# A change to a kernel

A Trainium2 kernel in raw Bass. Each change is traced through the code before it is run; then its result is given, and at the end why.

## The inputs

The reference program's inputs, by name, type and shape:

~~~text
x: float32 [8, 256, 128]
ctx_1024: float32 [8, 512, 128]
L0_attn_Wq: float32 [128, 128]
L0_attn_bq: float32 [128]
L0_attn_Wk: float32 [128, 128]
L0_attn_bk: float32 [128]
L0_attn_Wv: float32 [128, 128]
L0_attn_bv: float32 [128]
L0_attn_Wo: float32 [128, 128]
L0_attn_bo: float32 [128]
L0_xattn_Wq: float32 [128, 128]
L0_xattn_bq: float32 [128]
L0_xattn_Wk: float32 [128, 128]
L0_xattn_bk: float32 [128]
L0_xattn_Wv: float32 [128, 128]
L0_xattn_bv: float32 [128]
L0_xattn_Wo: float32 [128, 128]
L0_xattn_bo: float32 [128]
L0_ffn_router_w: float32 [8, 128]
L0_ffn_gate_w: float32 [8, 352, 128]
L0_ffn_up_w: float32 [8, 352, 128]
L0_ffn_down_w: float32 [8, 128, 352]
~~~

## The kernel

This version passes the check below. Parts that the changes do not touch are left out, as marked.

~~~python
# ... lines 1 to 3 stand in the diff
F32 = mybir.dt.float32
F32R = mybir.dt.float32r
BF16 = mybir.dt.bfloat16
I32 = mybir.dt.int32
U32 = mybir.dt.uint32
ALU = mybir.AluOpType
ACT = mybir.ActivationFunctionType
AX = mybir.AxisListType
P = 128
LN_EPS = 1e-5
H, E = 16, 8
G, J = 4, 4
NP = 3
PIECES_OF_ROWS = ((0, 0), (1, 0), (2, 0), (0, 1), (1, 1), (2, 1), (0, 2), (1, 2))
U = H // 2
SCALE = 1.0 / float(E) ** 0.5
CEILING = 30.0
CH = 16
END = ("y2", "x2T", "lg", "ct")
PROJ = ("q2", "k2", "v2", "nq", "nk")
SELF = ("qk1", "v1", "s1", "p1T", "y1", "x1T")
TURN = ("T0", "T1", "aT")
SLOTS = {0: (("q2", "Y"), ("k2", "X")), 1: (("qk1", "Y"), ("T0", "X"), ("T1", "Y")), 2: (("aT", "X"), ("worst", "Y")),
# ... lines 27 to 34 stand in the diff
def parts(i, B):
    return ((END if 1 <= i <= B else ()) + (PROJ if 0 <= i + 1 < B else ()) + (SELF if 0 <= i + 2 < B else ())
            + (TURN if i == B else ()) + (("worst",) if i == B else ())
# ... lines 38 to 50 stand in the diff
        return
    eng.compute_val(count)
    eng.wait_ge(w["sem"], w["n"])
    eng.wait_ge(sem, count)
def routing_buffers(sb, QT, NE):
    r = {n: sb(n, [P, QT, NE]) for n in ("rank", "position", "mine")}
    r["chosen"] = sb("chosen", [P, QT, NE], BF16)
    r.update({n: sb(n, [P, QT]) for n in ("top", "first", "slot_f")})
# ... lines 59 to 61 left out
    QT, NE = r["rank"].shape[1:]
    link(V.tensor_reduce(r["top"][:], logits, AX.X, ALU.max))
    for n in range(QT):
        last = V.scalar_tensor_tensor(r["rank"][:, n], logits[:, n], r["top"][:, n:n + 1], route["rank"], ALU.is_equal, ALU.mult)
    link(last)
    link(V.tensor_reduce(r["first"][:], r["rank"][:], AX.X, ALU.max))
    return V.tensor_tensor(r["chosen"][:], r["rank"][:], r["first"][:].unsqueeze(2).broadcast_to([P, QT, NE]), ALU.is_equal)
def count_chosen(mm, bank, r, w):
    NE = r["rank"].shape[2]
    first, second = r["chosen"][:, 0], r["chosen"][:, 1]
# ... lines 72 to 78 left out
    QT, NE = r["rank"].shape[1:]
# ... lines 80 to 110 left out
    link(V.tensor_tensor(r["before"][:], r["tiles"][:], r["ends"][:], ALU.subtract))
# ... lines 112 to 117 left out
def fill_up(eng, w, experts_, tiles, filled_up):
    NE, NT = w["list"]["over"].shape[1:]
    for e in experts_:
        start = e * (NT + 1) * P
        row = eng.value_load(w["list"]["next_slot"][0:1, e:e + 1], min_val=start, max_val=start + (NT + 1 - tiles) * P)
        eng.dma_start(w["slots"][bass.ds(row, tiles * P)].rearrange("(n p) c -> p n c", p=P),
                      w["empty"][:].unsqueeze(1).broadcast_to([P, tiles, w["empty"].shape[1]])).then_inc(filled_up, 16)
ROUTE_LINKS = 7
def attention(nc, ctx, w, io):
    B, S, D = io["x"].shape
# ... lines 128 to 143 stand in the diff
    v1 = sb("v1", [P, QT, D])
    negmax1 = sb("negmax1", [P, QT])
    shift1 = sb("shift1", [P, QT])
    p1 = sb("p1", [P, QT, S])
    sum1 = sb("sum1", [P, QT])
    rsum1 = sb("rsum1", [P, QT])
    p1T = sb("p1T", [P, QT, S])
    bv_cols = sb("bv_cols", [P, P])
    wvo = sb("wvo", [P, 2, D])
# ... lines 153 to 155 left out
    ve1 = sb("ve1", [P, QT])
    rstd1 = sb("rstd1", [P, QT])
    x1 = sb("x1", [P, QT, D])
    ctxb = sb("ctxb", [P, SC])
    qsplit = sb("qsplit", [P, NP, S], BF16)
    ksplit = sb("ksplit", [P, NP, SC], BF16)
    qrest = sb("qrest", [P, S])
    krest = sb("krest", [P, SC])
    sq = sb("sq", [P, S], BF16)
    sk = sb("sk", [P, SC], BF16)
    kst = sb("kst", [P, 2, U, SC], BF16)
    qst = sb("qst", [P, 2, 2, U, S], BF16)
    vaug = sb("vaug", [P, 2, KT, H, 32])
# ... lines 169 to 174 left out
    att_rows = sb("att_rows", [P, QT, E, H])
# ... lines 176 to 182 left out
    x2T = sb("x2T", [P, S])
    half = sb("half", [P, QT])
# ... lines 185 to 187 left out
    qd = nc.dram_tensor("q_parts", [NP, P, S], BF16).ap()
    step_of_numbers = sb("step_of_numbers", [P, QT, 4], I32)
    od = nc.dram_tensor("outputs_and_sums", [P, G, S], F32).ap()
    psS = ctx.enter_context(nc.psum_tensor("psS", [P, 2, J * S], F32))
# ... lines 192 to 201 stand in the diff
        sem(n) for n in ("tokens_ready", "routed", "chosen_ready", "slots_ready"))
    next_ready, listed, filled_up = sem("next_slots_ready"), sem("listed"), sem("filled_up")
    half_set, rden_rows_ready = sem("half_set"), sem("rden_rows_ready")
    negmax_ready, shift_ready, rsum_ready = sem("negmax_ready"), sem("shift_ready"), sem("rsum_ready")
    t1_ready, st1_ready, mv1_ready, ve1_ready, x1_ready = (
        sem(n) for n in ("t1_ready", "st1_ready", "mv1_ready", "ve1_ready", "x1_ready"))
    t2_ready, st2_ready, mv2_ready, ve2_ready, x2_ready = (
# ... lines 209 to 215 stand in the diff
    prod = sb("norm_products", [P, B])
    worst = sb("worst", [P, 1])
    worst_all = sb("worst_all", [1, 1])
    sq_ready, sk_ready = sem("sq_ready"), sem("sk_ready")
    heads_ready, vaug_cleared = sem("heads_ready"), sem("vaug_cleared")
    qd_in, kst_in, qst_in, qst_cleared = (sem(n) for n in ("qd_in", "kst_in", "qst_in", "qst_cleared"))
    ROWS = len(PIECES_OF_ROWS)
# ... lines 223 to 245 stand in the diff
                load_rows(i + 3)
            if i == B:
                sp.wait_ge(next_ready, 1)
                fill_up(sp, w, range(NE // 2), QT + 1, filled_up)
            if "attended" in steps:
                sp.wait_ge(o_taken, 2 * i)
# ... lines 252 to 261 stand in the diff
                    sp.wait_ge(aT_ready, i - 1)
# ... lines 263 to 293 stand in the diff
        def mm_whole(out_, l, r, start=True, stop=True, **k):
# ... lines 295 to 302 left out
        def step(name, i, p):
# ... lines 304 to 329 stand in the diff
                for kt in range(QT):
                    for n in range(QT):
# ... lines 332 to 338 stand in the diff
            elif name == "x1T":
                pe.wait_ge(x1_ready, i + 3)
# ... lines 341 to 349 stand in the diff
                for n in range(KT):
                    last = mm(bank[:, n * D:(n + 1) * D], ctxb[:, n * P:(n + 1) * P], w["wv2"][:])
            elif name == "nq":
                if i == -1:
                    pe.wait_ge(heads_ready, 1)
                pe.wait_ge(sq_ready, i + 2)
                last = mm(bank[:, 0:S], w["heads"][:], sq[:])
            elif name == "nk":
                pe.wait_ge(sk_ready, i + 2)
# ... lines 359 to 367 left out
            elif name == "ct":
                pe.wait_ge(chosen_ready, i)
                last = count_chosen(mm, bank, r, w)
            elif name in ("T0", "T1"):
                n = int(name == "T1")
                pe.wait_ge(o_taken, 2 * i)
# ... lines 374 to 390 stand in the diff
                pe.wait_ge(kst_in, KST_IN * (i + 1))
                pe.wait_ge(qst_in, QST_IN * (i + 1))
            if c >= 2 or i > 0:
                pe.wait_ge(probs_ready, CH * i + c - 1)
            for jj in range(J // 2):
                u = J // 2 * g + jj
                for n in range(P // 32):
                    last = mm_whole(psS[32 * n:32 * n + 32, c % 2, jj * 2 * S:(jj + 1) * 2 * S],
                              kst[:, p, u, kt * P + 32 * n:kt * P + 32 * n + 32], qst[:, p, :, u, :], tile_position=(0, 32 * n))
            last.then_inc(scores_done, 1)
# ... lines 401 to 409 left out
        def one(i, p, steps):
            cross = 0 <= i < B
            for c in range(CH):
                if cross and c + 1 < CH:
                    scores(i, p, c + 1)
                if cross and c == CH - 1 and "k2" in steps:
                    scores(i + 1, 1 - p, 0)
                for name, _ in SLOTS.get(c, ()):
                    if name in steps:
# ... lines 419 to 431 stand in the diff
                if cross:
                    act.wait_ge(scores_done, CH * i + c + 1)
                    if c >= NP2 or i > 0:
                        act.wait_ge(pv_done, CH * i + c + 1 - NP2)
# ... lines 436 to 460 stand in the diff
        fill_up(act, w, range(NE // 2, NE), QT + 1, filled_up)
    @block.vector
# ... lines 463 to 477 stand in the diff
                last = V.bn_stats(st[:, n, :], src[:, n, :])
            last.then_inc(st_ready, 1)
            wait_apart(dve, w, st_ready, count)
# ... lines 481 to 483 left out
            dve.wait_ge(mv_ready, count)
            V.tensor_scalar(ve[:], mv[:, :, 1], LN_EPS, None, ALU.add).then_inc(ve_ready, 1)
        def outputs(half, count):
            dve.wait_ge(pv_done, count)
            V.tensor_copy(oS[:, 2 * half:2 * half + 2], psO[:, 2 * half:2 * half + 2]).then_inc(o_taken, 1)
        def step(name, i, p):
            if name == "k2":
                if i >= 0:
                    dve.wait_ge(kst_in, KST_IN * (i + 1))
                    dve.wait_ge(sk_ready, i + 1)
                split("k2", i, ksplit, krest, SC, w["bcol"][:, 3:4], khigh_ready)
            elif name == "q2":
                if i >= 0:
                    dve.wait_ge(qd_in, QD_IN * (i + 1))
                    dve.wait_ge(sq_ready, i + 1)
                split("q2", i, qsplit, qrest, S, w["bcol"][:, 2:3], qhigh_ready)
            elif name == "v2":
# ... lines 501 to 518 stand in the diff
                bank = read(name, i)
                V.tensor_reduce(negmax1[:], bank[:].rearrange("p (t k) -> p t k", t=QT), AX.X, ALU.max,
                                negate=True).then_inc(negmax_ready, 1)
# ... lines 522 to 536 stand in the diff
                dve.wait_ge(rsum_ready, i + 3)
                for n in range(QT):
                    last = V.scalar_tensor_tensor(t1[:, n, :], bank[:, n * D:(n + 1) * D], rsum1[:, n:n + 1], xb[:, n, :],
# ... lines 540 to 546 stand in the diff
                n = int(name == "T1")
# ... lines 548 to 564 stand in the diff
                links = [0 if name == "lg" else 3]
                def link(ins):
                    links[0] += 1
                    ins.then_inc(routed, 1)
                    dve.wait_ge(routed, ROUTE_LINKS * (i - 1) + links[0])
# ... lines 570 to 581 stand in the diff
            elif name == "attended":
# ... lines 583 to 585 left out
                V.tensor_tensor(aT[:], oT[:, 0], rden[:], ALU.mult).then_inc(aT_ready, 1)
            elif name == "x1":
                dve.wait_ge(rstd1_ready, i + 3)
                if i > -2:
                    dve.wait_ge(x1b_ready, i + 2)
                for n in range(QT):
                    last = V.tensor_scalar(x1[:, n, :], t1[:, n, :], mv1[:, n, 0:1], rstd1[:, n:n + 1], ALU.subtract, ALU.mult)
                last.then_inc(x1_ready, 1)
# ... lines 594 to 604 left out
            elif name == "outputs1":
                outputs(1, CH * i)
                if i == B:
                    V.tensor_tensor(prod[:], w["qnorm"][:], w["knorm"][:], ALU.mult).then_inc(norms_ready, 1)
# ... lines 609 to 615 stand in the diff
            for name in DVE_ORDER:
                if name in steps:
                    step(name, i, p)
        dve.wait_ge(w["sem"], w["n"])
        dve.wait_ge(w["first_in"], 16 * len(w["first_loads"]))
        V.tensor_scalar(bv_cols[:], w["route_consts"]["ones"], w["bcol"][:, 4:5], None, ALU.mult).then_inc(bv_ready, 1)
        V.tensor_copy(w["heads"][:], w["same_head"]).then_inc(heads_ready, 1)
# ... lines 623 to 628 stand in the diff
            steps[0] += 1
            ins.then_inc(listed, 1)
            dve.wait_ge(listed, steps[0])
        list_tiles(V, link, w)
# ... lines 633 to 661 stand in the diff
            if "y2" in steps:
# ... lines 663 to 672 stand in the diff
            pool.wait_ge(x2_ready, i)
            for n in range(QT):
                Q.indirect_dma_start(out=w["slots"], out_offset=bass.IndirectOffsetOnAxis(ap=r["slot"][:, n:n + 1], axis=0),
                                     in_=x2s[:, n, :], in_offset=None).then_inc(w["scattered"], 16)
        def x1b_of(b):
            return w["x1b"][:, bass.ds(b, 1)].rearrange("p b t d -> p (b t) d")
        Q.memset(half[:], -0.5).then_inc(half_set, 1)
        Q.memset(qst[:].rearrange("p b h u s -> p (b h u s)").bitcast(F32), 0.0).then_inc(qst_cleared, 1)
        Q.memset(vaug[:, :, :, :, 2 * E:32], 0.0).then_inc(vaug_cleared, 1)
        Q.memset(vaug[:, :, :, :, E:2 * E], 1.0).then_inc(vaug_cleared, 1)
        Q.memset(w["empty"][:, 0:D], 0.0).then_inc(w["empty_ready"], 1)
        Q.iota(w["empty"][:, D:D + 4].bitcast(I32), [[0, 4]], base=B * S, channel_multiplier=1).then_inc(w["empty_ready"], 1)
        numbers = x2s[:, :, D:D + 4].bitcast(I32)
# ... lines 686 to 691 stand in the diff
def exact_attention(nc, ctx, w, io):
    B, S, D = io["x"].shape
    SC = io["ctxT"].shape[1] // B
    QT, KT = S // P, SC // P
    CHUNKS, MAXIMA = G * KT, H * QT
    def sb(name, shape, dt=F32):
        return ctx.enter_context(nc.sbuf_tensor(name, shape, dt))
    def sem(name):
        return w["whole"].enter_context(nc.semaphore("e_" + name))
    ctxb = sb("e_ctxb", [P, SC])
    qsplit = sb("e_qsplit", [P, 2, S], F32R)
    ksplit = sb("e_ksplit", [P, 2, SC], F32R)
    kst = sb("e_kst", [P, G, SC], F32R)
    qst = sb("e_qst", [P, G, J, S], F32R)
    vaug = sb("e_vaug", [P, KT, H, 32])
# ... lines 707 to 723 left out
    x2T = sb("e_x2T", [P, S])
    half = sb("e_half", [P, QT])
    qd = nc.dram_tensor("e_q_parts", [2, P, S], F32).ap()
# ... lines 727 to 729 left out
    psO = ctx.enter_context(nc.psum_tensor("e_psO", [P, G, S], F32))
    psX = ctx.enter_context(nc.psum_tensor("e_psX", [P, 512], F32))
    psY = ctx.enter_context(nc.psum_tensor("e_psY", [P, 512], F32))
    vaug_cleared, start = sem("vaug_cleared"), sem("batch_may_start")
    names = ("q2", "k2", "v2", "mT", "T0", "T1", "aT", "y2", "x2T", "lg", "ct")
    done = {n: sem(n + "_done") for n in names}
    took = {n: sem(n + "_taken") for n in names}
    ctx_in, kd_in, qd_in, md_in = sem("ctx_in"), sem("k_parts_out"), sem("q_parts_out"), sem("m_parts_out")
    kst_in, qst_in, mst_in = sem("kst_in"), sem("qst_in"), sem("m_rows_in")
    max_done, max_taken, scores_done, probs_ready, pv_done = (
        sem(n) for n in ("max_scores_done", "maximum_taken", "scores_done", "probs_ready", "pv_done"))
    o_taken, ve2_ready, rstd2_ready, x2_ready, step_done = (
        sem(n) for n in ("o_taken", "ve2_ready", "rstd2_ready", "x2_ready", "dve_step_done"))
# ... lines 743 to 747 left out
    def for_batches(eng, one, prepare=lambda: None, finish=lambda: None):
        eng.wait_ge(w["decided"], 1)
        flag = eng.value_load(w["unbounded"][0:1, 0:1], min_val=0, max_val=1)
        with eng.If(flag > 0):
            eng.drain().then_inc(entered, 1)
            eng.wait_ge(entered, ENGINES)
            prepare()
            with eng.Fori(0, B) as b:
                eng.wait_ge(start, b + CLEARED)
                one(b)
            eng.wait_ge(start, B + CLEARED)
            finish()
            eng.drain().then_inc(left, 1)
            eng.wait_ge(left, ENGINES)
# ... lines 762 to 765 left out
    def _(sp):
# ... lines 767 to 793 left out
        for_batches(sp, one, finish=finish)
    @block.tensor
    def _(pe):
        def mm(out_, l, r, start_=True, stop=True, **k):
            return nc.tensor.matmul(out_, l, r, start=start_, stop=stop, **k)
# ... lines 799 to 858 left out
    def _(act):
# ... lines 860 to 867 left out
    def _(dve):
        V = nc.vector
# ... lines 870 to 874 left out
        def one(b):
# ... lines 876 to 880 left out
            def read(name, bank):
                dve.wait_ge(done[name], b + 1)
                return bank
# ... lines 884 to 890 left out
            V.tensor_tensor(vaug[:, :, :, 0:E], read("v2", psX)[:].rearrange("p (t h e) -> p t h e", t=KT, h=H),
                            w["bv2"][:].rearrange("p (h e) -> p h e", h=H).unsqueeze(1).broadcast_to([P, KT, H, E]),
                            ALU.add).then_inc(took["v2"], 1)
# ... lines 894 to 903 left out
            for n, (name, bank) in enumerate((("T0", psX), ("T1", psY))):
                T = read(name, bank)[:].rearrange("p (h c) -> p h c", c=32)
# ... lines 906 to 922 left out
            V.tensor_copy(x2T[:], read("x2T", psX)[:, 0:S]).then_inc(took["x2T"], 1)
# ... lines 924 to 939 left out
    def _(pool):
        Q = nc.gpsimd
# ... lines 942 to 959 left out
def experts_buffers(nc, ctx, w, NS, D, F):
    FC = w["down"].shape[2]
    def sb(name, shape, dt=F32):
        return ctx.enter_context(nc.sbuf_tensor(name, shape, dt))
# ... lines 964 to 967 left out
def experts(nc, ctx, w, io):
    out = io["out"].rearrange("b s d -> (b s) d")
    NTOK, D = out.shape
    NT, NE, F = NTOK // P, w["gu"].shape[1], w["gu"].shape[2] // 2
# ... lines 972 to 974 left out
    def sem(name):
        return w["whole"].enter_context(nc.semaphore("x_" + name))
# ... lines 977 to 981 left out
    psY = ctx.enter_context(nc.psum_tensor("psYs", [P, 2, 512], F32))
    psX = ctx.enter_context(nc.psum_tensor("psXs", [P, 512], F32))
# ... lines 984 to 990 left out
        sem(n) for n in ("st3_ready", "mv3_ready", "ve3_ready", "rstd3_ready", "y3_ready"))
# ... lines 992 to 995 left out
    def _(dve):
        V = nc.vector
# ... lines 998 to 1026 left out
    def _(pe):
        def mm(out_, l, r, start=True, stop=True):
            return nc.tensor.matmul(out_, l, r, start=start, stop=stop)
        which = [pe.alloc_register(f"expert_of_tile{n}") for n in range(3)]
# ... lines 1031 to 1079 left out
    def _(act):
# ... lines 1081 to 1112 left out
        Q = nc.gpsimd
# ... lines 1114 to 1127 left out
def decoder_layer(nc, x, xT, ctxT, first_weights, weights, bias_rows, gate_up, down, out):
    B, S, D = x.shape
    NT = B * S // P
    NE, F = down.shape[0], down.shape[1]
    NS = NT + NE - 1
    io = {"x": x, "xT": xT, "ctxT": ctxT, "out": out}
    with ExitStack() as whole:
        def sb(name, shape, dt=F32):
            return whole.enter_context(nc.sbuf_tensor(name, shape, dt))
# ... lines 1137 to 1153 left out
        w["qnorm"], w["knorm"] = sb("qnorm", [P, B]), sb("knorm", [P, B])
        w["x1b"] = sb("x1b", [P, B, S // P, D])
        w["x1T"] = sb("x1T", [P, B, S])
# ... lines 1157 to 1174 left out
        w["background"] += [(w["down"][0:F - whole_tiles, :, F // P, :], down[:, whole_tiles:, :].rearrange("e k n -> k e n")),
                            (w["slots"][NE * (NT + 1) * P:], w["empty"][:])]
        w["sem"] = whole.enter_context(nc.semaphore("weights_in"))
        w["background_in"] = whole.enter_context(nc.semaphore("background_in"))
        w["empty_ready"] = whole.enter_context(nc.semaphore("empty_ready"))
# ... lines 1180 to 1189 left out
def _laid_out(x, ctx_1024, **inputs):
    import numpy as np
    plain = np.ascontiguousarray
    B, S, D = x.shape
    NE, F, _ = inputs["L0_ffn_gate_w"].shape
# ... lines 1195 to 1202 left out
    half, element, pair = p // U % 2, p // H, p % U
# ... lines 1204 to 1237 left out
~~~

## The check

Each version is built for the chip and then run in the instruction-level simulator with its race detector on. The run must end, and the outputs must be finite and agree with the reference within bounds. A version can fail by a data race, a semaphore race, a deadlock, NaN or inf, wrong values, a read of memory that it has not written, or a refusal by the build. The simulator fills memory that was never written with NaN and refuses most reads of bytes that still belong to an earlier tile.

## Change 1, to the kernel above

~~~diff
--- before.py
+++ after.py
@@ -1,3 +1,4 @@
+import itertools
 from contextlib import ExitStack
 import concourse.bass as bass
 from concourse import mybir
@@ -27,8 +28,12 @@
          3: (("s1", "Y"), ("v2", "X")), 5: (("v1", "Y"), ("p1T", "X")), 7: (("y2", "Y"),), 8: (("y1", "X"),), 10: (("x2T", "X"),),
          11: (("nq", "Y"),), 12: (("lg", "X"),), 13: (("nk", "Y"),), 14: (("ct", "X"),), 15: (("x1T", "Y"),)}
 ORDER = tuple(s for n in range(CH) for s in SLOTS.get(n, ()))
-BANK = dict(ORDER)
 SLOT = {step: n for n, steps in SLOTS.items() for step, _ in steps}
+OPENING = (("qk1", -2, "Y"), ("k2", -1, "X"), ("s1", -2, "Y"), ("v2", -1, "X"), ("qk1", -1, "Z"), ("p1T", -2, "X"), ("v1", -2, "Y"),
+           ("y1", -2, "X"), ("s1", -1, "Y"), ("x1T", -2, "X"), ("q2", -1, "X"), ("p1T", -1, "X"), ("v1", -1, "Y"), ("y1", -1, "X"),
+           ("nk", -1, "Y"), ("nq", -1, "X"), ("x1T", -1, "Y"))
+DVE_OPENING = (("k2", -1), ("s1", -2), ("v2", -1), ("p1T", -2), ("v1", -2), ("y1", -2), ("y1_statistics", -2), ("s1", -1), ("x1", -2),
+               ("x1T", -2), ("q2", -1), ("p1T", -1), ("v1", -1), ("y1", -1), ("y1_statistics", -1), ("nk", -1), ("nq", -1), ("x1", -1), ("x1T", -1))
 EXP_BEFORE = {"qk1": 2, "s1": 4}
 DVE_ORDER = ("outputs1", "T0", "T1", "aT", "worst", "q2", "k2", "s1", "v2", "attended", "v1", "p1T", "y2", "y2_statistics", "y1", "x2", "outputs0",
              "x2T", "y1_statistics", "nq", "lg", "x1", "nk", "ct", "x1T")
@@ -38,13 +43,12 @@
             + (("attended",) if 1 <= i < B else ()) + (("outputs0",) if 0 <= i < B else ()) + (("outputs1",) if 1 <= i <= B else ())
             + (("x1", "y1_statistics") if 0 <= i + 2 < B else ()) + (("x2", "y2_statistics") if 1 <= i <= B else ()))
 def fill_numbers(B):
-    at, count = {}, {"X": 0, "Y": 0}
-    for i in range(-2, B + 1):
-        for step, bank in ORDER:
-            if step in parts(i, B):
-                count[bank] += 1
-                at[step, i] = count[bank]
-    return at
+    at, bank_of, count = {}, {}, {"X": 0, "Y": 0, "Z": 0}
+    rounds = [(step, i, bank) for i in range(B + 1) for step, bank in ORDER if step in parts(i, B)]
+    for step, i, bank in OPENING + tuple(rounds):
+        count[bank] += 1
+        at[step, i], bank_of[step, i] = count[bank], bank
+    return at, bank_of
 def wait_apart(eng, w, sem, count):
     if isinstance(count, int):
         eng.wait_ge(sem, count)
@@ -128,16 +132,14 @@
     SC = io["ctxT"].shape[1] // B
     QT, KT = S // P, SC // P
     x_t = io["x"].rearrange("b (t p) d -> b p t d", p=P)
-    at = fill_numbers(B)
-    def number(step, i, back=0):
-        return at[step, i - back]
+    at, bank_of = fill_numbers(B)
     def x1T_of(b):
         return w["x1T"][:, bass.ds(b, 1)].rearrange("p b s -> p (b s)")
     def sb(name, shape, dt=F32):
         return ctx.enter_context(nc.sbuf_tensor(name, shape, dt))
     def sem(name):
         return w["whole"].enter_context(nc.semaphore(name))
-    xTb = sb("xTb", [P, S])
+    xTb = sb("xTb", [P, 2, S])
     xrow = sb("xrow", [P, QT, D])
     xb = sb("xb", [P, QT, D])
     qkT1 = sb("qkT1", [P, 2, S])
@@ -192,10 +194,15 @@
     psO = ctx.enter_context(nc.psum_tensor("psO", [P, G, S], F32))
     psX = ctx.enter_context(nc.psum_tensor("psX", [P, 512], F32))
     psY = ctx.enter_context(nc.psum_tensor("psY", [P, 512], F32))
-    ps = {"X": psX, "Y": psY}
-    filled = {"X": sem("X_filled"), "Y": sem("Y_filled")}
-    taken = {"X": sem("X_taken"), "Y": sem("Y_taken")}
-    xT_in, xrow_in, ctx_in = sem("xT_in"), sem("xrow_in"), sem("ctx_in")
+    ps = {"X": psX, "Y": psY, "Z": psO[:, 2:4].rearrange("p g s -> p (g s)")}
+    filled = {bank: sem(bank + "_filled") for bank in ps}
+    taken = {bank: sem(bank + "_taken") for bank in ps}
+    def filled_by(step, i):
+        return filled[bank_of[step, i]], at[step, i]
+    def taken_from(step, i):
+        return taken[bank_of[step, i]], at[step, i]
+    xT_in = [sem("xT_in0"), sem("xT_in1")]
+    xrow_in, ctx_in = sem("xrow_in"), sem("ctx_in")
     xb_ready, rstd1_ready, x1b_ready, rstd2_ready = (
         sem(n) for n in ("xb_ready", "rstd1_ready", "x1b_ready", "rstd2_ready"))
     tokens_ready, routed, chosen_ready, slots_ready = (
@@ -209,7 +216,7 @@
         sem(n) for n in ("t2_ready", "st2_ready", "mv2_ready", "ve2_ready", "x2_ready"))
     qhigh_ready, khigh_ready, rden_ready = sem("qhigh_ready"), sem("khigh_ready"), sem("rden_ready")
     qmid_ready, kmid_ready, qlow_ready, klow_ready = (sem(n) for n in ("qmid_ready", "kmid_ready", "qlow_ready", "klow_ready"))
-    w["banks_taken"] = [(taken[bank], max(n for (step, _), n in at.items() if BANK[step] == bank)) for bank in ("X", "Y")]
+    w["banks_taken"] = [(taken[bank], max(n for (step, i), n in at.items() if bank_of[step, i] == bank)) for bank in ("X", "Y")]
     o_out, att_in, aT_ready = sem("outputs_out"), sem("outputs_in"), sem("aT_ready")
     bv_ready, wvo_done, wvo_ready = sem("bv_cols_ready"), sem("wvo_done"), sem("wvo_ready")
     norms_ready, worst_ready, worst_all_ready = sem("norm_products_ready"), sem("worst_ready"), sem("worst_of_all_ready")
@@ -223,23 +230,55 @@
     QD_IN, QST_IN, KST_IN = 16, 6 * 16, ROWS * 16
     scores_done, probs_ready, pv_done, o_taken = (sem(n) for n in ("scores_done", "probs_ready", "pv_done", "o_taken"))
     block = w["block"]
+    def load_q(eng, i, q, halves):
+        eng.wait_ge(qd_in, QD_IN * (i + 2))
+        for first in range(0, ROWS, NP):
+            n = min(NP, ROWS - first)
+            for half in halves:
+                eng.dma_start(qst[16 * first + half:16 * (first + n):2, q, half].rearrange("p u s -> p (u s)"),
+                              qd[0:n].rearrange("n (e h u) s -> h (n e) (u s)", h=2, u=U)[half]).then_inc(qst_in, 16)
     def rounds(eng, one):
-        for i in range(-2, B + 1):
+        for i in range(B + 1):
             one(i, i % 2, parts(i, B))
     @block.sync
     def _(sp):
         for dst, src in w["first_loads"]:
             sp.dma_start(dst, src).then_inc(w["first_in"], 16)
-        load_x = lambda b: sp.dma_start(xTb[:], io["xT"][:, bass.ds(b * S, S)]).then_inc(xT_in, 16)
+        load_x = lambda b: sp.dma_start(xTb[:, b % 2], io["xT"][:, bass.ds(b * S, S)]).then_inc(xT_in[b % 2], 16)
         load_rows = lambda b: sp.dma_start(xrow[:], x_t[bass.ds(b, 1)].rearrange("b p t d -> p (b t) d")).then_inc(xrow_in, 16)
         load_ctx = lambda b: sp.dma_start(ctxb[:], io["ctxT"][:, bass.ds(b * SC, SC)]).then_inc(ctx_in, 16)
+        def load_next_x(i):
+            if i + 4 < B:
+                sp.wait_ge(*filled_by("v1", i))
+                load_x(i + 4)
+        def store_q(i):
+            sp.wait_ge(qlow_ready, i + 2)
+            sp.dma_start(qd.rearrange("n p s -> p n s"), qsplit[:]).then_inc(qd_in, 16)
+        def move_k(i, q):
+            sp.wait_ge(klow_ready, i + 2)
+            for n, (_, piece) in enumerate(PIECES_OF_ROWS):
+                sp.dma_start(kst[16 * n:16 * n + 16, q], ksplit[:, piece]).then_inc(kst_in, 16)
+        def load_background():
+            for dst, src in itertools.islice(background, 1):
+                sp.dma_start(dst, src).then_inc(w["background_in"], 16)
+        background = iter(w["background"])
         load_x(0)
+        load_ctx(0)
         load_rows(0)
-        load_ctx(0)
-        def load_next_x(i):
-            if i + 3 < B:
-                sp.wait_ge(filled[BANK["v1"]], number("v1", i))
-                load_x(i + 3)
+        load_x(1)
+        sp.wait_ge(xb_ready, 1)
+        load_rows(1)
+        load_background()
+        move_k(-1, 0)
+        sp.wait_ge(*filled_by("v2", -1))
+        load_ctx(1)
+        load_next_x(-2)
+        store_q(-1)
+        sp.wait_ge(qst_cleared, 1)
+        load_q(sp, -1, 0, (0,))
+        sp.wait_ge(xb_ready, 2)
+        load_rows(2)
+        load_next_x(-1)
         def one(i, p, steps):
             if 0 < i + 3 < B:
                 sp.wait_ge(xb_ready, i + 3)
@@ -252,10 +291,6 @@
                 if i > 1:
                     sp.wait_ge(att_in, 32 * (i - 1))
                 sp.dma_start(od, oS[:]).then_inc(o_out, 16)
-            if i == 0:
-                sp.wait_ge(w["empty_ready"], 2)
-                for dst, src in w["background"]:
-                    sp.dma_start(dst, src).then_inc(w["background_in"], 16)
             if "attended" in steps:
                 sp.wait_ge(o_out, 16 * i)
                 if i > 1:
@@ -263,31 +298,20 @@
                 for n in range(2):
                     rows = od.rearrange("(j r) g s -> r g j s", j=J)[E * n:E * n + E]
                     sp.dma_start(oT[:, n], rows.rearrange("e g j s -> (e g) j s")).then_inc(att_in, 16)
-            if i == -2:
-                load_next_x(i)
             if "k2" in steps:
                 q = 1 - p
-                if i >= 0:
-                    sp.wait_ge(qst_in, QST_IN * (i + 1))
-                sp.wait_ge(qlow_ready, i + 2)
-                sp.dma_start(qd.rearrange("n p s -> p n s"), qsplit[:]).then_inc(qd_in, 16)
+                sp.wait_ge(qst_in, QST_IN * (i + 1))
+                store_q(i)
                 if i >= 1:
                     sp.wait_ge(scores_done, CH * i)
-                sp.wait_ge(klow_ready, i + 2)
-                for n, (_, piece) in enumerate(PIECES_OF_ROWS):
-                    sp.dma_start(kst[16 * n:16 * n + 16, q], ksplit[:, piece]).then_inc(kst_in, 16)
-                sp.wait_ge(qd_in, QD_IN * (i + 2))
-                if i == -1:
-                    sp.wait_ge(qst_cleared, 1)
-                for first in range(0, ROWS, NP):
-                    n = min(NP, ROWS - first)
-                    for half in range(2):
-                        sp.dma_start(qst[16 * first + half:16 * (first + n):2, q, half].rearrange("p u s -> p (u s)"),
-                                     qd[0:n].rearrange("n (e h u) s -> h (n e) (u s)", h=2, u=U)[half]).then_inc(qst_in, 16)
+                move_k(i, q)
+                load_q(sp, i, q, (0, 1))
+                sp.wait_ge(*filled_by("v2", i))
                 if i + 2 < B:
-                    sp.wait_ge(filled[BANK["v2"]], number("v2", i))
                     load_ctx(i + 2)
                 load_next_x(i)
+                sp.wait_ge(w["empty_ready"], 2)
+                load_background()
         rounds(sp, one)
     @block.tensor
     def _(pe):
@@ -304,26 +328,25 @@
             beside_scores = 0 <= i < B
             mm = mm_columns if beside_scores else mm_whole
             turn = turn_columns if beside_scores else nc.tensor.transpose
-            bank = ps[BANK[name]]
-            fill = number(name, i)
+            bank = ps[bank_of[name, i]]
+            fill = at[name, i]
             if fill > 1:
-                pe.wait_ge(taken[BANK[name]], fill - 1)
+                pe.wait_ge(taken[bank_of[name, i]], fill - 1)
             if name == "qk1":
-                pe.wait_ge(xT_in, 16 * (i + 3))
-                mm(bank[:, 0:S], w["wq1"], xTb[:])
-                last = mm(bank[:, S:2 * S], w["wk1"], xTb[:])
+                pe.wait_ge(xT_in[i % 2], 16 * ((i + 2) // 2 + 1))
+                mm(bank[:, 0:S], w["wq1"], xTb[:, i % 2])
+                last = mm(bank[:, S:2 * S], w["wk1"], xTb[:, i % 2])
             elif name == "v1":
                 if i == -2:
                     pe.wait_ge(wvo_ready, 1)
                 for n in range(QT):
-                    last = mm(bank[:, n * D:(n + 1) * D], xTb[:, n * P:(n + 1) * P], wvo[:, 0])
+                    last = mm(bank[:, n * D:(n + 1) * D], xTb[:, i % 2, n * P:(n + 1) * P], wvo[:, 0])
             elif name == "s1":
                 if i == -2:
-                    pe.wait_ge(w["sem"], w["n"])
                     mm(psO[:, 0, 0:D], w["wv1T"], w["wo1"])
                     pe.wait_ge(bv_ready, 1)
                     mm(psO[:, 0, D:2 * D], bv_cols[:], w["wo1"]).then_inc(wvo_done, 1)
-                pe.wait_ge(taken[BANK["qk1"]], number("qk1", i))
+                pe.wait_ge(*taken_from("qk1", i))
                 for n in range(QT):
                     last = mm(bank[:, n * S:(n + 1) * S], qkT1[:, 0, n * P:(n + 1) * P], qkT1[:, 1, :])
             elif name == "p1T":
@@ -332,7 +355,7 @@
                         last = turn(bank[:, kt * S + n * P:kt * S + (n + 1) * P],
                                                    p1[:, n, kt * P:(kt + 1) * P], w["ident"])
             elif name == "y1":
-                pe.wait_ge(taken[BANK["v1"]], number("v1", i))
+                pe.wait_ge(*taken_from("v1", i))
                 for n in range(QT):
                     for kt in range(QT):
                         last = mm(bank[:, n * D:(n + 1) * D], p1T[:, kt, n * P:(n + 1) * P], v1[:, kt, :], start=kt == 0, stop=kt == QT - 1)
@@ -341,9 +364,11 @@
                 for n in range(QT):
                     last = turn(bank[:, n * P:(n + 1) * P], x1[:, n, :], w["ident"])
             elif name == "q2":
-                pe.wait_ge(taken[BANK["x1T"]], number("x1T", i, 1))
+                pe.wait_ge(*taken_from("x1T", i - 1))
                 last = mm(bank[:, 0:S], w["wq2"][:], x1T_of(i + 1))
             elif name == "k2":
+                if i == -1:
+                    pe.wait_ge(w["sem"], w["n"])
                 pe.wait_ge(ctx_in, 16 * (i + 2))
                 last = mm(bank[:], w["wk2"][:], ctxb[:])
             elif name == "v2":
@@ -374,17 +399,17 @@
                 for g in range(G):
                     last = nc.tensor.transpose(bank[:, g * P:(g + 1) * P], oS[:, g, n * P:(n + 1) * P], w["ident"])
             elif name == "aT":
-                pe.wait_ge(taken[BANK["T1"]], number("T1", i))
+                pe.wait_ge(*taken_from("T1", i))
                 for n in range(QT):
                     last = nc.tensor.transpose(bank[:, n * P:(n + 1) * P], att_rows[:, n].rearrange("p e h -> p (e h)"), w["ident"])
             elif name == "worst":
                 pe.wait_ge(worst_ready, 1)
                 last = nc.tensor.transpose(bank[0:1, 0:P], worst[:], w["ident"])
             else:
-                pe.wait_ge(taken[BANK["x2T"]], number("x2T", i))
+                pe.wait_ge(*taken_from("x2T", i))
                 for n in range(QT):
                     last = mm(bank[:, NE * n:NE * (n + 1)], x2T[:, n * P:(n + 1) * P], w["router"][:])
-            last.then_inc(filled[BANK[name]], 1)
+            last.then_inc(filled[bank_of[name, i]], 1)
         def scores(i, p, c):
             g, kt = c // KT, c % KT
             if c == 0:
@@ -419,13 +444,26 @@
                         step(name, i, p)
                 if cross:
                     times_v(i, p, c)
-            if i == -1:
-                pe.wait_ge(vaug_cleared, 2)
-                scores(0, 0, 0)
         pe.wait_ge(w["first_in"], 16 * len(w["first_loads"]))
+        for name, i, _ in OPENING:
+            step(name, i, i % 2)
+        pe.wait_ge(vaug_cleared, 2)
+        scores(0, 0, 0)
         rounds(pe, one)
     @block.scalar
     def _(act):
+        def projected(i):
+            bank = ps[bank_of["qk1", i]]
+            act.wait_ge(*filled_by("qk1", i))
+            nc.scalar.activation(qkT1[:, 0, :], bank[:, 0:S], ACT.Identity, bias=w["bcol"][:, 0:1])
+            nc.scalar.activation(qkT1[:, 1, :], bank[:, S:2 * S], ACT.Identity,
+                                 bias=w["bcol"][:, 1:2]).then_inc(taken[bank_of["qk1", i]], 1)
+        def exponentials(i):
+            act.wait_ge(shift_ready, i + 3)
+            for n in range(QT):
+                last = nc.scalar.activation(p1[:, n, :], ps[bank_of["s1", i]][:, n * S:(n + 1) * S], ACT.Exp, scale=SCALE,
+                                            bias=shift1[:, n:n + 1], accum_out=sum1[:, n:n + 1])
+            last.then_inc(taken[bank_of["s1", i]], 1)
         def one(i, p, steps):
             cross = 0 <= i < B
             for c in range(CH):
@@ -436,25 +474,22 @@
                     nc.scalar.activation(p2[:, c % NP2, :], psS[:, c % 2, :], ACT.Exp, scale=SCALE,
                                          bias=-CEILING).then_inc(probs_ready, 1)
                 if c == EXP_BEFORE["qk1"] and "qk1" in steps:
-                    bank = ps[BANK["qk1"]]
-                    act.wait_ge(filled[BANK["qk1"]], number("qk1", i))
-                    nc.scalar.activation(qkT1[:, 0, :], bank[:, 0:S], ACT.Identity, bias=w["bcol"][:, 0:1])
-                    nc.scalar.activation(qkT1[:, 1, :], bank[:, S:2 * S], ACT.Identity,
-                                         bias=w["bcol"][:, 1:2]).then_inc(taken[BANK["qk1"]], 1)
-                    if i == -2:
-                        act.wait_ge(wvo_done, 1)
-                        nc.scalar.activation(wvo[:].rearrange("p n d -> p (n d)"), psO[:, 0, 0:2 * D], ACT.Identity).then_inc(wvo_ready, 1)
+                    projected(i)
                 if c == EXP_BEFORE["s1"] and "s1" in steps:
-                    act.wait_ge(shift_ready, i + 3)
-                    for n in range(QT):
-                        last = nc.scalar.activation(p1[:, n, :], ps[BANK["s1"]][:, n * S:(n + 1) * S], ACT.Exp, scale=SCALE,
-                                                    bias=shift1[:, n:n + 1], accum_out=sum1[:, n:n + 1])
-                    last.then_inc(taken[BANK["s1"]], 1)
+                    exponentials(i)
         for dst, src in w["loads"]:
             act.dma_start(dst, src).then_inc(w["sem"], 16)
         act.wait_ge(half_set, 1)
         nc.scalar.activation(warm[:], half[:, 0:1], ACT.Exp)
         act.wait_ge(w["first_in"], 16 * len(w["first_loads"]))
+        projected(-2)
+        act.wait_ge(wvo_done, 1)
+        nc.scalar.activation(wvo[:].rearrange("p n d -> p (n d)"), psO[:, 0, 0:2 * D], ACT.Identity).then_inc(wvo_ready, 1)
+        exponentials(-2)
+        projected(-1)
+        exponentials(-1)
+        act.wait_ge(qst_cleared, 1)
+        load_q(act, -1, 0, (1,))
         rounds(act, one)
         act.wait_ge(next_ready, 1)
         act.wait_ge(w["empty_ready"], 2)
@@ -463,15 +498,15 @@
     def _(dve):
         V = nc.vector
         def read(name, i):
-            dve.wait_ge(filled[BANK[name]], number(name, i))
-            return ps[BANK[name]]
-        def took(name, ins):
-            ins.then_inc(taken[BANK[name]], 1)
+            dve.wait_ge(*filled_by(name, i))
+            return ps[bank_of[name, i]]
+        def took(name, i, ins):
+            ins.then_inc(taken[bank_of[name, i]], 1)
         def split(name, i, dst, rest, n, bias, high_ready):
             bank = read(name, i)
             V.tensor_scalar(dst[:, 0, :], bank[:, 0:n], bias, None, ALU.add).then_inc(high_ready, 1)
             dve.wait_ge(high_ready, i + 2)
-            took(name, V.scalar_tensor_tensor(rest[:], bank[:, 0:n], bias, dst[:, 0, :], ALU.add, ALU.subtract))
+            took(name, i, V.scalar_tensor_tensor(rest[:], bank[:, 0:n], bias, dst[:, 0, :], ALU.add, ALU.subtract))
         def statistics(src, src_ready, st, st_ready, mv, mv_ready, ve, ve_ready, count):
             dve.wait_ge(src_ready, count)
             for n in range(QT):
@@ -501,18 +536,18 @@
                 if i > 0:
                     dve.wait_ge(pv_done, CH * i)
                 bank = read(name, i)
-                took(name, V.tensor_tensor(vaug[:, 1 - p, :, :, 0:E], bank[:].rearrange("p (t h e) -> p t h e", t=KT, h=H),
+                took(name, i, V.tensor_tensor(vaug[:, 1 - p, :, :, 0:E], bank[:].rearrange("p (t h e) -> p t h e", t=KT, h=H),
                                            w["bv2"][:].rearrange("p (h e) -> p h e", h=H).unsqueeze(1).broadcast_to([P, KT, H, E]),
                                            ALU.add))
             elif name == "v1":
-                took(name, V.tensor_tensor(v1[:], read(name, i)[:, 0:QT * D].rearrange("p (t d) -> p t d", t=QT),
+                took(name, i, V.tensor_tensor(v1[:], read(name, i)[:, 0:QT * D].rearrange("p (t d) -> p t d", t=QT),
                                            wvo[:, 1:2].broadcast_to([P, QT, D]), ALU.add))
             elif name == "y2":
                 bank = read(name, i)
                 dve.wait_ge(x1b_ready, i)
                 V.tensor_tensor(t2[:], bank[:, 0:QT * D].rearrange("p (t d) -> p t d", t=QT), x1b_of(i - 1), ALU.add).then_inc(t2_ready, 1)
                 dve.wait_ge(t2_ready, i)
-                dve.sem_inc(taken[BANK[name]], 1)
+                dve.sem_inc(taken[bank_of[name, i]], 1)
             elif name == "y2_statistics":
                 statistics(t2, t2_ready, st2, st2_ready, mv2, mv2_ready, ve2, ve2_ready, i)
             elif name == "s1":
@@ -522,15 +557,15 @@
                 dve.wait_ge(negmax_ready, i + 3)
                 V.tensor_scalar(shift1[:], negmax1[:], SCALE, None, ALU.mult).then_inc(shift_ready, 1)
             elif name == "nq":
-                took(name, V.tensor_reduce(w["qnorm"][:, bass.ds(i + 1, 1)], read(name, i)[:, 0:S], AX.X, ALU.max))
+                took(name, i, V.tensor_reduce(w["qnorm"][:, bass.ds(i + 1, 1)], read(name, i)[:, 0:S], AX.X, ALU.max))
             elif name == "nk":
-                took(name, V.tensor_reduce(w["knorm"][:, bass.ds(i + 1, 1)], read(name, i)[:], AX.X, ALU.max))
+                took(name, i, V.tensor_reduce(w["knorm"][:, bass.ds(i + 1, 1)], read(name, i)[:], AX.X, ALU.max))
             elif name == "p1T":
                 bank = read(name, i)
                 V.reciprocal(rsum1[:], sum1[:]).then_inc(rsum_ready, 1)
-                took(name, V.tensor_copy(p1T[:].rearrange("p t d -> p (t d)"), bank[:]))
+                took(name, i, V.tensor_copy(p1T[:].rearrange("p t d -> p (t d)"), bank[:]))
             elif name == "x2T":
-                took(name, V.tensor_copy(x2T[:], read(name, i)[:, 0:S]))
+                took(name, i, V.tensor_copy(x2T[:], read(name, i)[:, 0:S]))
             elif name == "y1":
                 bank = read(name, i)
                 dve.wait_ge(xb_ready, i + 3)
@@ -540,7 +575,7 @@
                                                   ALU.mult, ALU.add)
                 last.then_inc(t1_ready, 1)
                 dve.wait_ge(t1_ready, i + 3)
-                dve.sem_inc(taken[BANK[name]], 1)
+                dve.sem_inc(taken[bank_of[name, i]], 1)
             elif name == "y1_statistics":
                 statistics(t1, t1_ready, st1, st1_ready, mv1, mv1_ready, ve1, ve1_ready, i + 3)
             elif name in ("T0", "T1"):
@@ -548,17 +583,17 @@
                 T = read(name, i)[:].rearrange("p (h c) -> p h c", c=32)
                 V.reciprocal(rden_rows[:, n, :], T[:, :, E]).then_inc(rden_rows_ready, 1)
                 dve.wait_ge(rden_rows_ready, n + 1)
-                took(name, V.tensor_tensor(att_rows[:, n].rearrange("p e h -> p h e"), T[:, :, 0:E],
+                took(name, i, V.tensor_tensor(att_rows[:, n].rearrange("p e h -> p h e"), T[:, :, 0:E],
                                            rden_rows[:, n, :].unsqueeze(2).broadcast_to([P, H, E]), ALU.mult))
             elif name == "aT":
                 V.tensor_copy(aT[:], read(name, i)[:, 0:S]).then_inc(aT_ready, 1)
                 dve.wait_ge(aT_ready, i)
-                dve.sem_inc(taken[BANK[name]], 1)
+                dve.sem_inc(taken[bank_of[name, i]], 1)
             elif name == "worst":
                 bank = read(name, i)
                 V.tensor_reduce(worst_all[:], bank[0:1, 0:P], AX.X, ALU.max).then_inc(worst_all_ready, 1)
                 dve.wait_ge(worst_all_ready, 1)
-                dve.sem_inc(taken[BANK[name]], 1)
+                dve.sem_inc(taken[bank_of[name, i]], 1)
                 V.tensor_scalar(w["unbounded"][:], worst_all[:], 0.98 * (CEILING / SCALE) ** 2, 0.0,
                                 ALU.is_le, ALU.is_equal).then_inc(w["decided"], 1)
             elif name in ("lg", "ct"):
@@ -570,12 +605,12 @@
                 bank = read(name, i)
                 if name == "lg":
                     choose(V, link, r, w["route_consts"], bank[:, 0:NE * QT].rearrange("p (t e) -> p t e", t=QT)).then_inc(chosen_ready, 1)
-                    dve.sem_inc(taken[BANK[name]], 1)
+                    dve.sem_inc(taken[bank_of[name, i]], 1)
                 else:
                     if i > 1:
                         dve.wait_ge(w["scattered"], 32 * (i - 1))
                     place_chosen(V, link, r, w, bank).then_inc(slots_ready, 1)
-                    dve.sem_inc(taken[BANK[name]], 1)
+                    dve.sem_inc(taken[bank_of[name, i]], 1)
                     if i == B - 1:
                         V.tensor_copy(w["list"]["next_slot"][:], w["next_slot"][0:1]).then_inc(next_ready, 1)
                     assert links[0] == ROUTE_LINKS
@@ -609,7 +644,7 @@
                     dve.wait_ge(norms_ready, 1)
                     V.tensor_reduce(worst[:], prod[:], AX.X, ALU.max).then_inc(worst_ready, 1)
             elif name == "x1T":
-                took(name, V.tensor_copy(x1T_of(i + 2), read(name, i)[:, 0:S]))
+                took(name, i, V.tensor_copy(x1T_of(i + 2), read(name, i)[:, 0:S]))
         def x1b_of(b):
             return w["x1b"][:, bass.ds(b, 1)].rearrange("p b t d -> p (b t) d")
         def one(i, p, steps):
@@ -623,6 +658,8 @@
         V.tensor_copy(w["counting"][:, 0], w["route_consts"]["earlier"])
         V.tensor_copy(w["counting"][:, 1], w["route_consts"]["ones"])
         V.tensor_copy(w["next_slot"][:], w["route_consts"]["region"])
+        for name, i in DVE_OPENING:
+            step(name, i, i % 2)
         rounds(dve, one)
         steps = [0]
         def link(ins):
@@ -633,29 +670,46 @@
     @block.gpsimd
     def _(pool):
         Q = nc.gpsimd
+        def rows_and_bias(i):
+            pool.wait_ge(xrow_in, 16 * (i + 3))
+            if i > -2:
+                pool.wait_ge(t1_ready, i + 2)
+            Q.tensor_tensor(xb[:], xrow[:], w["bo1"][:].unsqueeze(1).broadcast_to([P, QT, D]), ALU.add).then_inc(xb_ready, 1)
+        def pieces_of_q(i):
+            pool.wait_ge(*taken_from("q2", i))
+            Q.tensor_copy(qsplit[:, 1, :], qrest[:]).then_inc(qmid_ready, 1)
+            pool.wait_ge(qmid_ready, i + 2)
+            Q.tensor_tensor(qsplit[:, 2, :], qrest[:], qsplit[:, 1, :], ALU.subtract).then_inc(qlow_ready, 1)
+        def pieces_of_k(i):
+            pool.wait_ge(*taken_from("k2", i))
+            Q.tensor_copy(ksplit[:, 1, :], krest[:]).then_inc(kmid_ready, 1)
+            pool.wait_ge(kmid_ready, i + 2)
+            Q.tensor_tensor(ksplit[:, 2, :], krest[:], ksplit[:, 1, :], ALU.subtract).then_inc(klow_ready, 1)
+        def square_of_q(i):
+            if i >= 0:
+                pool.wait_ge(*filled_by("nq", i - 1))
+            Q.tensor_tensor(sq[:], qsplit[:, 0, :], qsplit[:, 0, :], ALU.mult).then_inc(sq_ready, 1)
+        def square_of_k(i):
+            if i >= 0:
+                pool.wait_ge(*filled_by("nk", i - 1))
+            Q.tensor_tensor(sk[:], ksplit[:, 0, :], ksplit[:, 0, :], ALU.mult).then_inc(sk_ready, 1)
+        def root1(i):
+            pool.wait_ge(ve1_ready, i + 3)
+            Q.tensor_tensor(rstd1[:], ve1[:], half[:], ALU.pow).then_inc(rstd1_ready, 1)
+        def x1_and_bias(i):
+            pool.wait_ge(x1_ready, i + 3)
+            Q.tensor_tensor(x1b_of(i + 2), x1[:], w["bo2"][:].unsqueeze(1).broadcast_to([P, QT, D]), ALU.add).then_inc(x1b_ready, 1)
         def one(i, p, steps):
             if "qk1" in steps:
-                pool.wait_ge(xrow_in, 16 * (i + 3))
-                if i > -2:
-                    pool.wait_ge(t1_ready, i + 2)
-                Q.tensor_tensor(xb[:], xrow[:], w["bo1"][:].unsqueeze(1).broadcast_to([P, QT, D]), ALU.add).then_inc(xb_ready, 1)
+                rows_and_bias(i)
             if "k2" in steps:
-                pool.wait_ge(taken[BANK["q2"]], number("q2", i))
-                Q.tensor_copy(qsplit[:, 1, :], qrest[:]).then_inc(qmid_ready, 1)
-                pool.wait_ge(qmid_ready, i + 2)
-                Q.tensor_tensor(qsplit[:, 2, :], qrest[:], qsplit[:, 1, :], ALU.subtract).then_inc(qlow_ready, 1)
-                pool.wait_ge(taken[BANK["k2"]], number("k2", i))
-                Q.tensor_copy(ksplit[:, 1, :], krest[:]).then_inc(kmid_ready, 1)
-                pool.wait_ge(kmid_ready, i + 2)
-                Q.tensor_tensor(ksplit[:, 2, :], krest[:], ksplit[:, 1, :], ALU.subtract).then_inc(klow_ready, 1)
+                pieces_of_q(i)
+                pieces_of_k(i)
             if i > 1 and "y2" in steps:
                 scatter(i - 1)
             if "k2" in steps:
-                if i >= 0:
-                    for name in ("nq", "nk"):
-                        pool.wait_ge(filled[BANK[name]], number(name, i, 1))
-                Q.tensor_tensor(sq[:], qsplit[:, 0, :], qsplit[:, 0, :], ALU.mult).then_inc(sq_ready, 1)
-                Q.tensor_tensor(sk[:], ksplit[:, 0, :], ksplit[:, 0, :], ALU.mult).then_inc(sk_ready, 1)
+                square_of_q(i)
+                square_of_k(i)
             if i > 1 and "y2" in steps:
                 pool.wait_ge(w["scattered"], 32 * (i - 1))
                 Q.tensor_tensor(numbers, numbers, step_of_numbers[:], ALU.add).then_inc(tokens_ready, 1)
@@ -663,10 +717,8 @@
                 pool.wait_ge(ve2_ready, i)
                 Q.tensor_tensor(rstd2[:], ve2[:], half[:], ALU.pow).then_inc(rstd2_ready, 1)
             if "qk1" in steps:
-                pool.wait_ge(ve1_ready, i + 3)
-                Q.tensor_tensor(rstd1[:], ve1[:], half[:], ALU.pow).then_inc(rstd1_ready, 1)
-                pool.wait_ge(x1_ready, i + 3)
-                Q.tensor_tensor(x1b_of(i + 2), x1[:], w["bo2"][:].unsqueeze(1).broadcast_to([P, QT, D]), ALU.add).then_inc(x1b_ready, 1)
+                root1(i)
+                x1_and_bias(i)
         def scatter(i):
             pool.wait_ge(slots_ready, i)
             pool.wait_ge(tokens_ready, i)
@@ -686,6 +738,16 @@
         Q.iota(numbers, [[P, QT], [0, 4]], base=0, channel_multiplier=1).then_inc(tokens_ready, 1)
         Q.iota(step_of_numbers[:], [[0, QT], [0, 4]], base=S, channel_multiplier=0)
         pool.wait_ge(w["sem"], w["n"])
+        rows_and_bias(-2)
+        pieces_of_k(-1)
+        square_of_k(-1)
+        root1(-2)
+        x1_and_bias(-2)
+        rows_and_bias(-1)
+        pieces_of_q(-1)
+        square_of_q(-1)
+        root1(-1)
+        x1_and_bias(-1)
         rounds(pool, one)
         pool.wait_ge(filled_up, 16 * NE)
         scatter(B)
~~~

### Trace

1. Hunks in order.
   - Import `itertools`.
   - `OPENING` (PE order) and `DVE_OPENING` replace rounds -2 and -1. `BANK` goes.
   - `fill_numbers` returns numbers and banks, with a third bank Z.
   - `xTb` becomes `[P, 2, S]`.
   - `ps["Z"]` is `psO[:, 2:4]`. `filled_by`/`taken_from` and two `xT_in` semaphores appear.
   - `banks_taken` is recomputed.
   - `load_q` is split by halves, and SP gets an explicit prologue with `background` spread out.
   - PE: waits renamed, the `w["sem"]` wait moved from `s1` to `k2`, opening loop added.
   - ACT: `projected` and `exponentials` helpers, plus half of `load_q`.
   - DVE: renames and the opening loop. Pool: helpers and prologue.

2. Fill numbers.
   - X: k2(-1)=1, v2(-1)=2, p1T(-2)=3, y1(-2)=4, x1T(-2)=5, q2(-1)=6, p1T(-1)=7, y1(-1)=8, nq(-1)=9.
   - Y: qk1(-2)=1, s1(-2)=2, v1(-2)=3, s1(-1)=4, v1(-1)=5, nk(-1)=6, x1T(-1)=7.
   - Z: qk1(-1)=1.
   - Each PE step waits on `taken` of its own bank to reach fill-1, so increments on one bank cannot pass each other.

3. `xTb` slots. qk1(-2) waits `xT_in[0]` for 16, qk1(-1) waits `xT_in[1]` for 16, and qk1(0) waits `xT_in[0]` for 32. The reload of slot 0 is `load_x(2)` after `filled_by("v1", -2)`. v1 is the last reader of that slot and PE matmuls complete in order. Each semaphore has one load in flight. Batch 3 goes to slot 1 after v1(-1). Sound.

4. Does Z collide with the `wvo` scratch? S=256 is given by the shape of `x`, so `bank[:, S:2*S]` ends at column 512. `psO[:, 0]` lies in the first 2 KiB bank and `psO[:, 2:4]` is all of the second. ACT reads `psO[:, 0, 0:2 * D]` while PE may write Z: different banks. Before `times_v` of batch 0 touches them, s1(-1) has waited `taken_from("qk1", -1)` and v1(-2) has waited `wvo_ready`.

5. The moved weights wait. k2(-1) stands second in `OPENING` and waits `w["sem"]`; s1(-2), third, follows it on PE. `bv_ready` is still awaited before the second scratch matmul. Every later weight reader comes after this wait.

6. `qkT1` reuse. `projected(-1)` follows `exponentials(-2)` on ACT. The latter waits `shift_ready` 1, which DVE gives after s1(-2) is filled, so PE has finished reading `qkT1`.

7. Who orders `p1` between ACT and PE? ACT writes `p1[:, n, :]` in `exponentials(i)` and signals only by `last.then_inc(taken[bank_of["s1", i]], 1)`, the Y count. PE reads it in step `p1T` with `turn(..., p1[:, n, kt * P:(kt + 1) * P], w["ident"])`. Could the branch hold a wait out of view? Old line 329 is `elif name == "p1T":`, lines 330 and 331 are the two `for` lines, and 332 is the `turn`. The new hunk ends at line 352 and the next begins at 355, again leaving exactly the two loops. The branch has no wait of its own.

8. What closed this in the old order? Slot 5 is `(("v1", "Y"), ("p1T", "X"))`. v1 came first and waited `taken["Y"]` at its fill minus one, the s1 release, so ACT had finished `p1`. The later rounds keep that order.

9. The new order puts `("p1T", -2, "X")` before `("v1", -2, "Y")`. PE's waits in the `OPENING` steps up to p1T(-2):
   - qk1(-2): `xT_in[0]` 16.
   - k2(-1): `w["sem"]` and `ctx_in`.
   - s1(-2): Y taken 1, `bv_ready`, and the qk1 release.
   - v2(-1): X taken 1.
   - qk1(-1): `xT_in[1]` 16, with no taken wait as fill is 1.
   - p1T(-2): X taken 2.

   X taken 2 is DVE's v2(-1) addition. Does DVE await ACT's exponential before it? `DVE_OPENING` begins k2(-1), s1(-2), v2(-1). s1 ends with the `shift_ready` increment; v2 waits `filled_by("v2", -1)` and, as i is not above 0, nothing from `pv_done`. No ACT signal enters there. Y taken 2 is first awaited at v1(-2), after the transposes.

10. Timing from there. After the shift, ACT starts two ACTIVATEs of 256 columns. The Trainium skill's ScalarE page gives about 280 ns + 0.833 ns per element with a pointer bias, so each is near 490 ns. DVE's v2 addition of 512 PSUM columns takes near 660 ns by the VectorE page's PSUM row. PE can then read `p1[:, 1]` while the second ACTIVATE is writing it. Whatever the exact times, no chain of semaphores orders the write of `p1` before this read. On this first use the bytes could also be unwritten, but the overlap itself is the conflict.

11. The second instance: `("p1T", -1, "X")` waits X taken 6, released by DVE's q2(-1). DVE's order s1(-1), x1, x1T, q2 carries no wait for `exponentials(-1)`, and v1(-1), which would wait Y taken 4, comes afterwards. Unordered again. DVE's `V.reciprocal(rsum1[:], sum1[:])` rests on the p1T fill and so loses its order against `accum_out=sum1` as well.

12. Deadlock search. Pool `rows_and_bias(-2)` needs `xrow_in` 16, which SP issues early. `load_rows(1)` waits `xb_ready` 1. `move_k(-1, 0)` needs k2's release and Pool's pieces. `root1(-2)` needs y1(-2) and its statistics on DVE, and x1T(-2) then frees q2(-1). `store_q(-1)` follows q2 and does not hold back anything q2 needs. No cycle among the printed lines.

13. `qst` halves. SP starts 3 DMAs and ACT 3, giving `QST_IN` = 96. Both engines wait `qst_cleared` and `qd_in` 16, and the halves write alternate rows. The full total is awaited at i = 0. The length of `w["background"]` is left out, so whether all its entries get issued cannot be counted.

14. Weighing. The first fault met is the transpose of `p1` on TensorE in p1T(-2), unordered with ScalarE's exponentials. It holds on every schedule as a missing order, and the race detector should report it before any output is compared. NaN from unwritten `p1` is a less likely first report. The expectation is a data race on `p1`.

Verdict before the run: it fails with a data race (chance of passing: 4 in 100).

### Result

The version failed with a data race.

~~~text
RaceCondition: Single-core race (core 0)
READ(p1) without proper synchronization with prior op WRITE(p1) which is Activation instruction #7, but this READ is only synchronized with Activation instructions through #5.
Prior Instruction I-3411 : ACT Activation wait:S[shift_ready]>=1 out=[dt.float32@p1_set:[[512, 128], [1, 256]], dt.float32@sum1_set:[[2, 128], [1, 1]]] in=[dt.float32@psY_set:[[512, 128], [1, 256]], dt.float32@shift1_set:[[2, 128], [1, 1]], 0.35355339059327373, 0] func=ActivationFunctionType.Exp 
Current Instruction I-394 :  PE Matmult wait:S[X_taken]>=2 out=[dt.float32@psX_set:[[512, 128], [1, 128]]] in=[dt.float32@first_weights_sb_set+261:[[389, 128], [1, 128]], dt.float32@p1_set:[[512, 128], [1, 128]]] start_tensor_calc=True stop_tensor_calc=True is_transpose=True tile_size=(128, 128) tile_position=(0, 0) 
~~~

## Trying a fix

Steps 7 to 11 found this: PE Matmult I-394 in `p1T` waits `X_taken` 2, which orders it only through Activation #5, while I-3411, Activation #7, writes `p1` and `sum1`. The branch needs the `s1` release itself. Waiting there covers both opening instances and DVE's `sum1` read behind the fill.

~~~diff
--- before.py
+++ after.py
@@ -351,4 +351,5 @@
                     last = mm(bank[:, n * S:(n + 1) * S], qkT1[:, 0, n * P:(n + 1) * P], qkT1[:, 1, :])
             elif name == "p1T":
+                pe.wait_ge(*taken_from("s1", i))
                 for kt in range(QT):
                     for n in range(QT):
~~~

PE now waits `Y_taken` 2 and 4 before the opening transposes; ACT's exponentials need only fills that PE issued earlier, so no cycle arises. In the rounds `v1` already awaited that count, and its own release follows the counted ones. The remaining risk is a hidden fault: the spread background loads have a left-out length, and left-out lines may rest on the old order. Chance of passing: 82 in 100.

The patched version passed the check.

The run confirms that the added wait orders both opening reads; the patched version was not run on a chip. It cures the fault and keeps the new order. The forecast's "need only fills" is too narrow: ScalarE's `act.wait_ge(wvo_done, 1)` and `shift_ready` stand before them too. Both rest on work that PE issued earlier. The pass also shows that its two feared faults did not stop this check.

## Why change 1 failed

Rule, from the message and the code: a read on one engine needs a semaphore chain back to the write on another. A wait on one bank's count carries the released work and what its releaser had itself awaited; DVE's release of v2(-1) carries nothing from the exponentials.

Before the change, v1's wait for its fill minus one covered `p1` by order alone. A chip is exposed too: the Trainium skill's architecture page says that engines run in parallel, ordered only by semaphores, and calls unsynced access to the same memory a real hazard.

The trace in hindsight. Step 9 decided it: its list of PE waits shows that the s1 release comes after the read. Step 8 correctly named the old protection. The recounts of fills, 96 for `QST_IN` and about 658 ns for the addition hold.

The pair timed in step 10 is the second half of `p1`; the reported operands carry no offset and so are likely the first half, written by the first ACTIVATE.

Step 11's second instance, p1T(-1), and its `sum1` doubt are real in the code. The patched version has neither, since the added wait serves every call and precedes the p1T fill that DVE reads. Its pass bears out step 12's deadlock search. Step 13 left the background count open on an unprinted list.

To carry over. When steps that share PSUM banks are reordered, check for each step whether its SBUF inputs were ordered only by a neighbour's bank wait, here v1's wait for fill minus one covering `p1`, and whether that wait still comes before the read.
